# A change to a kernel

A Trainium2 kernel in raw Bass. Each change is traced through the code before it is run; then its result is given, and at the end why.

## The inputs

From the reference program:

~~~python
kernel_name = 'mk_seq_preln_d1_jaxref_r8_2951e1'
_drawn_inputs = setup_inputs
def setup_inputs(seed: int=0):
    np.random.seed(seed)
    _w = jnp.asarray
    def _L0_attn_setup():
        import jax, jax.numpy as jnp
        import numpy as np
        DIM = 128
        HEADS = 16
        DIM_HEAD = 64
        SCALE = 16.0
        EPS = 1e-05
        def layernorm(x, g):
            mean = jnp.mean(x, axis=-1, keepdims=True)
            var = jnp.var(x, axis=-1, keepdims=True)
            return (x - mean) * jax.lax.rsqrt(var + EPS) * g
        def l2norm(t):
            return t / jnp.maximum(jnp.linalg.norm(t, axis=-1, keepdims=True), 1e-12)
        key = jax.random.key(seed)
        ks = jax.random.split(key, 5)
        inner = HEADS * DIM_HEAD
        x = jax.random.normal(ks[0], (2, 256, DIM), dtype=jnp.float32)
        Wq = jax.random.normal(ks[1], (inner, DIM), dtype=jnp.float32) * 0.02
        Wkv = jax.random.normal(ks[2], (2 * DIM_HEAD, DIM), dtype=jnp.float32) * 0.02
        Wout = jax.random.normal(ks[3], (DIM, inner), dtype=jnp.float32) * 0.02
        g1 = jnp.ones((DIM,), dtype=jnp.float32)
        g2 = jnp.ones((DIM,), dtype=jnp.float32)
        return {'x': x, 'g1': g1, 'Wq': Wq, 'Wkv': Wkv, 'Wout': Wout, 'g2': g2}
    _L0_attn_in = _L0_attn_setup()
    def _L0_ffn_setup():
        import jax, jax.numpy as jnp
        import numpy as np
        import math
        N_EXP = 8
        TOP_K = 2
        CAPACITY_FACTOR = 1.25
        def _capacity(num_tokens):
            cap = math.floor(TOP_K * CAPACITY_FACTOR * num_tokens / N_EXP)
            cap += cap % 2
            return int(cap)
        key = jax.random.key(seed)
        k1, k2, k3, k4 = jax.random.split(key, 4)
        B, C, d = (4, 128, 128)
        x = jax.random.normal(k1, (B, C, d), dtype=jnp.float32)
        w_g = jax.random.normal(k2, (d, N_EXP), dtype=jnp.float32) * 0.02
        c_fc = jax.random.normal(k3, (N_EXP, d, 4 * d), dtype=jnp.float32) * 0.02
        c_proj = jax.random.normal(k4, (N_EXP, 4 * d, d), dtype=jnp.float32) * 0.02
        return {'x': x, 'w_g': w_g, 'c_fc': c_fc, 'c_proj': c_proj}
    _L0_ffn_in = _L0_ffn_setup()
    _d = {'L0_attn_x': _L0_attn_in['x'], 'L0_attn_g1': _L0_attn_in['g1'], 'L0_attn_Wq': _L0_attn_in['Wq'], 'L0_attn_Wkv': _L0_attn_in['Wkv'], 'L0_attn_Wout': _L0_attn_in['Wout'], 'L0_attn_g2': _L0_attn_in['g2'], 'L0_ffn_w_g': _L0_ffn_in['w_g'], 'L0_ffn_c_fc': _L0_ffn_in['c_fc'], 'L0_ffn_c_proj': _L0_ffn_in['c_proj']}
    _x0 = _d['L0_attn_x']
    _d['L0_attn_x'] = jax.random.normal(jax.random.fold_in(jax.random.key(seed), 1), (8, 512, 128), dtype=_x0.dtype)
    del _x0
    return _d
def setup_inputs(seed=0):
    import zlib
    import numpy as np
    out = dict(_drawn_inputs(seed))
    spreads = {'L0_attn_g1': (1.0, 0.2), 'L0_attn_g2': (1.0, 0.2)}
    factors = {}
    for name, (base, spread) in spreads.items():
        noise = np.random.default_rng([zlib.crc32(name.encode()), seed]).standard_normal(out[name].shape)
        drawn = base * np.exp(spread * noise) if base else spread * noise
        out[name] = jnp.asarray(drawn.astype(out[name].dtype))
    for name, factor in factors.items():
        out[name] = (out[name] * factor).astype(out[name].dtype)
    return out
~~~

## The kernel

This version passes the check below. Parts that the changes do not touch are left out, as marked.

~~~python
from contextlib import ExitStack
import numpy as np
import concourse.bass as bass
from concourse import mybir
ALU = mybir.AluOpType
ACT = mybir.ActivationFunctionType
F32 = mybir.dt.float32
BF16 = mybir.dt.bfloat16
F32R = mybir.dt.float32r
U32 = mybir.dt.uint32
I32 = mybir.dt.int32
AX_X = mybir.AxisListType.X
P = 128
TOPK = 2
EPS = 1e-5
SCALE = 16.0
CAPACITY_FACTOR = 1.25
A_JOBS = {
    0: [[], [], ["xnT"]],
    1: [["kv"], ["q0"], ["q1"]],
    2: [["q2"], ["q3"], ["q4"]],
    3: [["q5"], ["q6"], ["q7"]],
    4: [[], ["qT0"], ["qT1"]],
    5: [["qT2"], ["qT3"], []],
    6: [[], ["qT4"], ["qT5"]],
    7: [["qT6"], ["kT"], ["qT7"]],
}
Q_SUMS = {2: [0, 1, 2], 3: [3, 4], 4: [5, 6], 5: [7]}
Q_SCALES = {3: (0, {1: [0], 2: [1]}), 4: (0, {0: [2], 1: [3]}), 5: (1, {1: [0], 2: [1]}), 6: (1, {0: [2], 1: [3]})}
ORDER = ["oT6", "xnT", "oT7", "kv", "q0", "q1", "q2", "q3", "q4", "oT0", "q5", "q6", "oT1", "q7", "oT2", "qT0", "qT1",
         "oT3", "qT2", "qT3", "oT4", "x1T", "qT4", "qT5", "oT5", "qT6", "kT", "qT7"]
FIRST_ORDER = ["xnT", "kv"] + [f"q{j}" for j in range(8)] + [f"qT{p}" for p in range(7)] + ["kT", "qT7"]
ROOT_STEPS = 8
def build(nc, x, g1, wqT, wkvT, woT, g2, w_g, c_fc, c_proj, out):
    B, N, D = x.shape
    NT = N // P
    T = B * N
    HD = wqT.shape[1]
    DH = wkvT.shape[1] // 2
    H = HD // DH
    PAIRS = H // 2
    E = w_g.shape[1]
    F = c_fc.shape[2]
    FC = F // P
    CAP = int(TOPK * CAPACITY_FACTOR * T / E)
    CAP += CAP % 2
    CT = CAP // P
    GT = 2
    GR = CT // GT
    ROW = D + 2
    FAR = 1.0e6
    TINY_Q = (1e-12 / SCALE) ** 2
    TINY_K = 1e-24
    PADS = 16
    assert D == P and DH == 64 and NT == 4 and PAIRS == 8 and CT % GT == 0 and E % 2 == 0
    x_t = x.rearrange("b (t p) d -> b p t d", p=P)
    out_t = out.rearrange("b (t p) d -> p (b t) d", p=P)
    fc_t = c_fc
    proj_t = c_proj.rearrange("e (c p) d -> e p c d", p=P)
    dispatch = nc.dram_tensor("dispatch", [E * CAP, ROW], F32, kind="Internal").ap()
    combine = nc.dram_tensor("combine", [TOPK * T, D], F32, kind="Internal").ap()
# ... lines 62 to 65 left out
    with ExitStack() as ctx:
        def sb(name, shape, dt=F32):
            return ctx.enter_context(nc.sbuf_tensor(name, shape, dt))
        def ps(name, shape, dt=F32):
            return ctx.enter_context(nc.psum_tensor(name, shape, dt))
        def sem(name):
            return ctx.enter_context(nc.semaphore(name))
# ... lines 73 to 81 left out
        before = sb("before", [P, P], BF16)
# ... lines 83 to 113 left out
        o_tok = sb("o_tok", [P, 2, NT, 2 * DH])
        oT = sb("oT", [P, PAIRS, N])
        x_res = sb("x_res", [P, NT, D])
        y_tok = sb("y_tok", [P, NT, D])
        yn = sb("yn", [P, NT, D])
# ... lines 119 to 160 left out
        h_ps = [t[:].rearrange("p a (c n) -> p (a c) n", n=GT * P) for t in scores]
        (wq_in, wkv_in, wo_in, wg_in, g_in, init_done, x_loaded, xres_loaded,
         consts_ready, pool_const, memset_ready) = [sem(n) for n in (
            "wq_in", "wkv_in", "wo_in", "wg_in", "g_in", "init_done", "x_loaded", "xres_loaded",
            "consts_ready", "pool_const", "memset_ready")]
        (scores_ready, exp_done, masked, pv_ready, o_normed) = [sem(n) for n in (
            "scores_ready", "exp_done", "masked", "pv_ready", "o_normed")]
        (xn_ready, xnT_ps, xnT_hi_ready, xnT_ready, kv_ps, kv_out, q_ps, q_squared,
         q_summed, q_guarded, q_root, q_normed, k_guarded, k_root, k_normed, kT_ps, kT_hi_ready, kT_ready, qT_ps, qT_hi_ready, qT_ready,
         v_ready, w_hi_ready, w_split) = [sem(n) for n in (
# ... lines 171 to 173 left out
            "qT_ps", "qT_hi_ready", "qT_ready", "v_ready", "w_hi_ready", "w_split")]
        (oT_ps, oT_ready, y_ps, y_copied, y_normed, y_scaled, x1_ready, x1_kept, rows_ready, x1T_ps, x1T_ready, lg_ps,
         lg_ready, gap_ready, gap_exp_ready, mask_ready, rank_ps, rank_out, slots_ready, dispatched) = [sem(n) for n in (
            "oT_ps", "oT_ready", "y_ps", "y_copied", "y_normed", "y_scaled", "x1_ready", "x1_kept", "rows_ready", "x1T_ps",
            "x1T_ready", "lg_ps", "lg_ready", "gap_ready", "gap_exp_ready", "mask_ready", "rank_ps", "rank_out",
            "slots_ready", "dispatched")]
# ... lines 180 to 190 left out
        def bank(job):
            return rotating[ORDER.index(job) % 2]
        def past(n):
            return max(n, 0) if isinstance(n, int) else n
        def batches(eng, run):
            run(0, False, True)
            with eng.Fori(1, B - 1) as b:
                run(b, True, True)
            run(B - 1, True, False)
        def score_blocks(s):
            return {0: [(0, 0, 512, 0)], 1: [(1, 128, 384, 0), (3, 384, 128, 384)], 2: [(2, 256, 256, 0)]}[s]
        def prob_block(jt, it):
            return {0: it * P, 1: 512 + (it - 1) * P, 2: 1024 + (it - 2) * P, 3: 896}[jt]
        W_ITERS = E // 2
        GROUPS = 2 * GR
        def expert_pairs(eng, run):
            run(0)
            with eng.Fori(1, W_ITERS - 1) as m:
                run(m)
            run(W_ITERS - 1)
        comb_a = q_sq[:].rearrange("p a n -> p (a n)").rearrange("p (t d) -> p t d", d=D)
        comb_b = oT[:].rearrange("p a n -> p (a n)").rearrange("p (t d) -> p t d", d=D)
        @block.sync
        def _(sp):
            sp.dma_start(x_in[:], x_t[0]).then_inc(x_loaded, 16)
            sp.dma_start(wkv_in_sb, wkvT).then_inc(wkv_in, 16)
            sp.dma_start(wq_in_sb, wqT).then_inc(wq_in, 16)
            sp.dma_start(x_res[:], x_t[0]).then_inc(xres_loaded, 16)
            sp.dma_start(wo_sb[:], woT.rearrange("(c p) d -> p c d", p=P)).then_inc(wo_in, 16)
            sp.dma_start(wg_sb[:], w_g).then_inc(wg_in, 16)
            sp.wait_ge(memset_ready, 3)
            sp.dma_start(combine_init, zero_rows[:].unsqueeze(1).broadcast_to(
                [P, combine_init.shape[1], 4 * D])).then_inc(init_done, 16)
            def next_x(b):
                sp.wait_ge(xn_ready, past(b))
                sp.dma_start(x_in[:], x_t[b]).then_inc(x_loaded, 16)
            next_x(1)
            with sp.Fori(2, B) as b:
                next_x(b)
                sp.wait_ge(x1_ready, past(b - 1))
                sp.dma_start(x_res[:], x_t[b - 1]).then_inc(xres_loaded, 16)
            sp.wait_ge(x1_ready, past(B - 1))
            sp.dma_start(x_res[:], x_t[B - 1]).then_inc(xres_loaded, 16)
            def expert_loads(m, first):
                for u in range(2):
                    e = m * 2 + u
                    if not first:
                        sp.wait_ge(y2_ps, past(GROUPS * (m - 1) + GR * (u + 1)))
                    sp.dma_start(fc_sb[u][:], fc_t[e]).then_inc(w_loaded[u], 16)
                    sp.dma_start(proj_sb[u][:], proj_t[e]).then_inc(w_loaded[u], 16)
                    if first and u == 0:
                        sp.wait_ge(dispatched, PADS + 128 * B)
                    if not first:
                        sp.wait_ge(y2_ready, past(GROUPS * (m - 1) + GR * (u + 1)))
                    sp.dma_start(xt[u][:], dispatch_e[e]).then_inc(xt_loaded[u], 16)
            expert_loads(0, True)
            with sp.Fori(1, W_ITERS) as m:
                expert_loads(m, False)
            for i in range(2):
                sp.wait_ge(sent[i], 16 * GT * W_ITERS * GR)
            for c in range(4):
                t0 = c * 8
                sp.dma_start(comb_a[:, t0:t0 + 8, :], combine_k[0][:, t0:t0 + 8, :]).then_inc(comb_loaded[c], 16)
                sp.dma_start(comb_b[:, t0:t0 + 8, :], combine_k[1][:, t0:t0 + 8, :]).then_inc(comb_loaded[c], 16)
            for c in range(4):
                t0 = c * 8
                sp.wait_ge(out_ready, c + 1)
                sp.dma_start(out_t[:, t0:t0 + 8, :], x1_all[:, t0:t0 + 8, :]).then_inc(stored, 16)
            sp.wait_ge(stored, 64)
        @block.gpsimd
        def _(pool):
            nc.gpsimd.dma_start(g1_col[:], g1.rearrange("(p o) -> p o", o=1)).then_inc(g_in, 16)
            nc.gpsimd.dma_start(g2_row[:], g2.rearrange("(o d) -> o d", o=1).broadcast_to([P, D])).then_inc(g_in, 16)
            nc.gpsimd.memset(ident[:], 0.0).then_inc(pool_const, 1)
            nc.gpsimd.memset(before[:], 1.0).then_inc(pool_const, 1)
            nc.gpsimd.memset(ones[:], 1.0).then_inc(pool_const, 1)
            nc.gpsimd.iota(e_down[:], pattern=[[0, NT], [-1, E]], base=E, channel_multiplier=0,
                           allow_small_or_imprecise_dtypes=True).then_inc(pool_const, 1)
            nc.gpsimd.iota(token_id[:], pattern=[[P, NT]], base=0, channel_multiplier=1,
                           allow_small_or_imprecise_dtypes=True).then_inc(pool_const, 1)
            nc.gpsimd.memset(minus_half[:], -0.5).then_inc(pool_const, 1)
            pool.wait_ge(pool_const, 6)
            nc.gpsimd.affine_select(out=ident[:], in_=ident[:], compare_op=ALU.not_equal, fill=1.0, base=0,
                                    pattern=[[-1, P]], channel_multiplier=1).then_inc(consts_ready, 1)
            nc.gpsimd.affine_select(out=before[:], in_=before[:], compare_op=ALU.is_gt, fill=0.0, base=0,
                                    pattern=[[1, P]], channel_multiplier=-1).then_inc(consts_ready, 1)
            def keys_norm(n):
                pool.wait_ge(k_guarded, n + 1)
                nc.gpsimd.tensor_tensor(k_rn[:], k_ss[:], minus_half[:], ALU.pow).then_inc(k_root, 1)
                pool.wait_ge(k_root, n + 1)
                for a in range(2):
                    last = nc.gpsimd.tensor_tensor(k_two[:, :, a, :], kv_sb[:, :, 0:DH],
                                                   k_rn[:].unsqueeze(2).broadcast_to([P, NT, DH]), ALU.mult)
                last.then_inc(k_normed, 1)
            def keep_x1(b):
                pool.wait_ge(rows_ready, b + 1)
                nc.gpsimd.tensor_copy(x1_all[:, bass.ds(b * NT, NT), :], yn[:])
                nc.gpsimd.tensor_copy(rows[:, :, 1, 0:D], rows[:, :, 0, 0:D]).then_inc(x1_kept, 1)
            def q_scale(n, half, its):
                pool.wait_ge(q_root, ROOT_STEPS * (2 * n + half + 1))
                for it in its:
                    q = q_tok[:, it, half * 512:half * 512 + 512].rearrange("p (h d) -> p h d", d=DH)
                    nc.gpsimd.tensor_tensor(q, q, q_unit[:, half, it, :].unsqueeze(2).broadcast_to([P, 8, DH]),
                                            ALU.mult).then_inc(q_normed, 1)
            def causal(b, p, s):
                pool.wait_ge(exp_done, 24 * b + 3 * p + s + 1)
                pool.sem_inc(waits_apart, 1)
                for jt, i0, n, c in score_blocks(s):
                    v = probs[:, p % 2, :, 512 * s + c:512 * s + c + P]
                    last = nc.gpsimd.affine_select(out=v, in_=v, compare_op=ALU.is_ge, fill=0.0, base=0,
                                                   pattern=[[0, 2], [1, P]], channel_multiplier=-1)
                last.then_inc(masked, 1)
            def dispatch_rows(b, parts):
                for i in parts:
                    if i == 0:
                        pool.wait_ge(slots_ready, b + 1)
                        pool.wait_ge(x1_kept, b + 1)
                        pool.wait_ge(dispatched, PADS + 128 * b)
                        pool.sem_inc(waits_apart, 1)
                    k, it = 1 - i // NT, i % NT
                    pool.indirect_dma_start(
                        out=dispatch, out_offset=bass.IndirectOffsetOnAxis(ap=slot_u[:, it, k:k + 1], axis=0),
                        in_=rows[:, it, k, :], in_offset=None, bounds_check=E * CAP - 1,
                        oob_is_err=False).then_inc(dispatched, 16)
            pool.wait_ge(memset_ready, 4)
            pool.dma_start(dispatch_init, pad_rows[:].rearrange("p q r -> p (q r)").unsqueeze(1).broadcast_to(
                [P, dispatch_init.shape[1], 4 * ROW])).then_inc(dispatched, 16)
            keys_norm(0)
            for half in range(2):
                q_scale(0, half, range(NT))
            def run(b, has_rows, has_next):
                for p in range(PAIRS):
                    for s in range(3):
                        causal(b, p, s)
                        if has_next and p == 2 and s == 2:
                            keys_norm(b + 1)
                        if has_next and p in Q_SCALES and s in Q_SCALES[p][1]:
                            q_scale(b + 1, Q_SCALES[p][0], Q_SCALES[p][1][s])
                        if p == 6 and s == 1 and not (isinstance(b, int) and b == 0):
                            keep_x1(b - 1)
                        if has_rows and 3 * p + s < TOPK * NT:
                            dispatch_rows(b - 2, [3 * p + s])
            run(0, False, True)
            run(1, False, True)
            with pool.Fori(2, B - 1) as b:
                run(b, True, True)
            run(B - 1, True, False)
            dispatch_rows(B - 2, range(TOPK * NT))
            keep_x1(B - 1)
            dispatch_rows(B - 1, range(TOPK * NT))
            pool.wait_ge(init_done, 16)
            def groups(m):
                for u in range(2):
                    pool.wait_ge(dest_ready, 2 * m + u + 1)
                    pool.sem_inc(waits_apart, 1)
                    for r in range(GR):
                        k = GR * u + r
                        pool.wait_ge(y2_ready, GROUPS * m + k + 1)
                        pool.sem_inc(waits_apart, 1)
                        for i in range(GT):
                            t = GT * r + i
                            pool.indirect_dma_start(
                                out=combine, out_offset=bass.IndirectOffsetOnAxis(ap=dest_u[u][:, t:t + 1], axis=0),
                                in_=y_sb[:, k % 2, i, :], in_offset=None, bounds_check=TOPK * T - 1,
                                oob_is_err=False).then_inc(sent[k % 2], 16)
            expert_pairs(pool, groups)
            for i in range(2):
                pool.wait_ge(sent[i], 16 * GT * W_ITERS * GR)
        @block.scalar
        def _(act):
            def q_copy(n, j):
                half, it = divmod(j, NT)
                act.wait_ge(q_ps, 8 * n + j + 1)
                act.wait_ge(qT_ps, past(8 * n))
                act.wait_ge(q_summed, past(8 * n))
                src = bank(f"q{j}")
                nc.scalar.copy(q_tok[:, it, half * 512:half * 512 + 512], src[:])
                nc.scalar.activation(q_sq[:, j, :], src[:], ACT.Square).then_inc(q_squared, 1)
            def qT_copy(n, p):
                act.wait_ge(qT_ps, 8 * n + p + 1)
                src = bank(f"qT{p}")
                nc.scalar.copy(qT[0:DH, p, 0, :], src[0:DH, :])
                nc.scalar.copy(qT[DH:P, p, 1, :], src[DH:P, :]).then_inc(qT_hi_ready, 1)
            def oT_copy(b, p):
                act.wait_ge(oT_ps, 8 * b + p + 1)
                if p == 0:
                    act.wait_ge(y_ps, past(NT * b))
                nc.scalar.copy(oT[:, p, :], bank(f"oT{p}")[:]).then_inc(oT_ready, 1)
            def jobs(n, p, place):
                for job in A_JOBS[p][place] if p in A_JOBS else []:
                    if job.startswith("qT"):
                        qT_copy(n, int(job[2:]))
                    elif job.startswith("q"):
                        q_copy(n, int(job[1:]))
            def exp(b, p, s):
                act.wait_ge(scores_ready, 24 * b + 3 * p + s + 1)
                act.wait_ge(pv_ready, past(16 * b + 2 * (p - 1)))
                n = (512, 512, 256)[s]
                c = 512 * s
                slot = (p + s) % 2
                nc.scalar.activation(probs[:, p % 2, :, c:c + n], scores[slot][:, :, 0:n], ACT.Exp,
                                     scale=SCALE).then_inc(exp_done, 1)
            def gap_exponential(b):
                act.wait_ge(gap_ready, b + 1)
                nc.scalar.activation(gap_exp[:], gap[:], ACT.Exp).then_inc(gap_exp_ready, 1)
            for j in range(8):
                q_copy(0, j)
            for p in range(PAIRS):
                qT_copy(0, p)
            def run(b, has_prev, has_next):
                for p in range(PAIRS):
                    exp(b, p, 0)
                    exp(b, p, 1)
                    if p < 2 and has_prev:
                        oT_copy(b - 1, p + 6)
                    if p >= 3:
                        oT_copy(b, 0 if p == 3 else p - 2)
                    if has_next:
                        jobs(b + 1, p, 0)
                    exp(b, p, 2)
                    if has_next:
                        jobs(b + 1, p, 1)
                    if p == 3:
                        oT_copy(b, 1)
                    if has_next:
                        jobs(b + 1, p, 2)
                    if p == 6 and has_prev:
                        gap_exponential(b - 1)
            batches(act, run)
            oT_copy(B - 1, 6)
            oT_copy(B - 1, 7)
            gap_exponential(B - 1)
            def groups(m):
                for k in range(GROUPS):
                    g = GROUPS * m + k
                    act.wait_ge(h_ready, g + 1)
                    act.wait_ge(y2_ps, past(g - 1))
                    nc.scalar.activation(hT[:, k % 2], h_ps[k % 2], ACT.Gelu).then_inc(gelu_done, 1)
            expert_pairs(act, groups)
        @block.tensor
        def _(pe):
            def scores_step(b, p, s):
                g = 24 * b + 3 * p + s
                pe.wait_ge(exp_done, past(g - 1))
                if s == 0:
                    pe.wait_ge(qT_ready, 8 * b + p + 1)
                    if p == 0:
                        pe.wait_ge(kT_ready, b + 1)
                slot = scores[(p + s) % 2]
                for jt, i0, n, c in score_blocks(s):
                    for k_part in (kT_hi, kT_lo):
                        for head in range(2):
                            last = nc.tensor.matmul(slot[:, head, c:c + n], k_part[:, jt * P:jt * P + P],
                                                    qT[:, p, head, i0:i0 + n], start=(k_part is kT_hi),
                                                    stop=(k_part is kT_lo))
                last.then_inc(scores_ready, 1)
            def values(b, p, head, extra=None):
                h = 16 * b + 2 * p + head
                pe.wait_ge(o_normed, past(h - 1))
                if extra is not None:
                    extra()
                pe.wait_ge(masked, 24 * b + 3 * p + 3)
                if p == 0:
                    pe.wait_ge(v_ready, b + 1)
                for it in range(NT):
                    for jt in range(it + 1):
                        c = prob_block(jt, it)
                        last = nc.tensor.matmul(pv_v[head][:, it, :], probs[:, p % 2, head, c:c + P],
                                                v_one[:, jt, :], start=(jt == 0), stop=(jt == it))
                last.then_inc(pv_ready, 1)
            def evacuated(job, n):
                for name, done in (("oT", oT_ready), ("qT", qT_ready), ("x1T", x1T_ready), ("xnT", xnT_ready),
                                   ("kv", kv_out), ("kT", kT_ready), ("q", q_squared)):
                    if job.startswith(name):
                        of_eight = name in ("oT", "qT", "q")
                        return done, (8 * n + int(job[len(name):]) + 1 if of_eight else n + 1)
            def batch_of(job, b):
                return b - 1 if job in ("oT6", "oT7", "x1T") else b if job.startswith("oT") else b + 1
            def bank_user(job, b, has_prev, has_next):
                at = ORDER.index(job)
                for other in reversed(ORDER[at % 2:at:2]):
                    if other in ("oT6", "oT7", "x1T"):
                        there = has_prev
                    else:
                        there = other.startswith("oT") or has_next
                    if there:
                        return evacuated(other, batch_of(other, b))
                return evacuated(ORDER[-2 + at % 2], b)
            def first_bank_user(job):
                before = [o for o in FIRST_ORDER[:FIRST_ORDER.index(job)] if bank(o) is bank(job)]
                return evacuated(before[-1], 0) if before else None
            def transposes_in(tile_of, dst):
                for it in range(NT):
                    last = nc.tensor.transpose(dst[:, it * P:it * P + P], tile_of(it), ident[:])
                return last
            def a_job(n, job, free):
                dst = bank(job)
                if free is not None:
                    pe.wait_ge(*free)
                if job == "xnT":
                    pe.wait_ge(xn_ready, n + 1)
                    transposes_in(lambda it: xn[:, it, :], dst).then_inc(xnT_ps, 1)
                elif job == "kv":
                    pe.wait_ge(xnT_ready, n + 1)
                    for it in range(NT):
                        tile = slice(it * P, it * P + P)
                        nc.tensor.matmul(dst[:, tile], xnT_hi[:, tile], wkv_hi[:], start=True, stop=False)
                        nc.tensor.matmul(dst[:, tile], xnT_hi[:, tile], wkv_lo[:], start=False, stop=False)
                        last = nc.tensor.matmul(dst[:, tile], xnT_lo[:, tile], wkv_hi[:], start=False, stop=True)
                    last.then_inc(kv_ps, 1)
                elif job == "kT":
                    pe.wait_ge(k_normed, n + 1)
                    transposes_in(lambda it: k_two[:, it].rearrange("p a d -> p (a d)"), dst).then_inc(kT_ps, 1)
                elif job.startswith("qT"):
                    p = int(job[2:])
                    pe.wait_ge(q_normed, 8 * n + (4 if p < 4 else 8))
                    transposes_in(lambda it: q_tok[:, it, p * P:p * P + P], dst).then_inc(qT_ps, 1)
                else:
                    half, it = divmod(int(job[1:]), NT)
                    tile, heads = slice(it * P, it * P + P), slice(half * 512, half * 512 + 512)
                    nc.tensor.matmul(dst[:], xnT_hi[:, tile], wq_hi[:, heads], start=True, stop=False)
                    nc.tensor.matmul(dst[:], xnT_hi[:, tile], wq_lo[:, heads], start=False, stop=False)
                    nc.tensor.matmul(dst[:], xnT_lo[:, tile], wq_hi[:, heads],
                                     start=False, stop=True).then_inc(q_ps, 1)
            def o_transposes(b, p, free):
                pe.wait_ge(o_normed, 16 * b + 2 * p + 2)
                pe.wait_ge(*free)
                transposes_in(lambda it: o_tok[:, p % 2, it, :], bank(f"oT{p}")).then_inc(oT_ps, 1)
            def out_projection(b, it):
                pe.wait_ge(oT_ready, 8 * b + 8)
                for c in range(PAIRS):
                    last = nc.tensor.matmul(pv[(it + 1) % 2][:, y_cols], oT[:, c, it * P:it * P + P],
                                            wo_sb[:, c, :], start=(c == 0), stop=(c == PAIRS - 1))
                last.then_inc(y_ps, 1)
            def x1_transposes(b, free):
                pe.wait_ge(rows_ready, b + 1)
                pe.wait_ge(*free)
                transposes_in(lambda it: rows[:, it, 0, 0:D], bank("x1T")).then_inc(x1T_ps, 1)
            def router(b):
                pe.wait_ge(x1T_ready, b + 1)
                for it in range(NT):
                    last = nc.tensor.matmul(pv[1][:, 384 + it * E:384 + it * E + E], x1T[:, it * P:it * P + P],
                                            wg_sb[:], start=True, stop=True)
                last.then_inc(lg_ps, 1)
            def ranks(b):
                pe.wait_ge(mask_ready, b + 1)
                W2 = TOPK * E
                m = mask[:].rearrange("p t k e -> p t (k e)")
                for it in range(NT + 1):
                    for jt in range(min(it + 1, NT)):
                        last = nc.tensor.matmul(pv[1][:, 384 + it * W2:384 + it * W2 + W2],
                                                before[:] if jt == it else ones[:], m[:, jt, :],
                                                start=(jt == 0), stop=(jt == min(it, NT - 1)))
                last.then_inc(rank_ps, 1)
            pe.wait_ge(consts_ready, 2)
            for job in FIRST_ORDER:
                if job == "kv":
                    pe.wait_ge(w_split, 2)
                a_job(0, job, first_bank_user(job))
            pe.wait_ge(wo_in, 16)
            pe.wait_ge(wg_in, 16)
            def run(b, has_prev, has_next):
                for p in range(PAIRS):
                    pb, pp = (b, p - 1) if p >= 1 else (b - 1, 7)
                    has_values = p >= 1 or has_prev
                    def jobs(place):
                        if has_next and p in A_JOBS:
                            for job in A_JOBS[p][place]:
                                a_job(b + 1, job, bank_user(job, b, has_prev, has_next))
                    def free(job):
                        return bank_user(job, b, has_prev, has_next)
                    scores_step(b, p, 0)
                    if p < 2 and has_prev:
                        o_transposes(b - 1, p + 6, free(f"oT{p + 6}"))
                    if p >= 4:
                        o_transposes(b, p - 2, free(f"oT{p - 2}"))
                    scores_step(b, p, 1)
                    if has_values:
                        project = has_prev and p in (2, 3)
                        values(pb, pp, 0, (lambda: out_projection(b - 1, 2 * p - 3)) if project else None)
                    if p == 3:
                        o_transposes(b, 0, free("oT0"))
                    if p == 6 and has_prev:
                        x1_transposes(b - 1, free("x1T"))
                    jobs(0)
                    scores_step(b, p, 2)
                    jobs(1)
                    if has_values:
                        extra = None
                        if has_prev:
                            extra = {1: lambda: out_projection(b - 1, 0), 2: lambda: out_projection(b - 1, 2),
                                     6: lambda: router(b - 1), 7: lambda: ranks(b - 1)}.get(p)
                        values(pb, pp, 1, extra)
                    if p == 3:
                        o_transposes(b, 1, free("oT1"))
                    jobs(2)
            batches(pe, run)
            b = B - 1
            o_transposes(b, 6, evacuated("oT5", b))
            values(b, 7, 0)
            values(b, 7, 1)
            o_transposes(b, 7, evacuated("oT6", b))
            for it in range(NT):
                if it < 2:
                    pe.wait_ge(o_normed, 16 * b + 16)
                else:
                    pe.wait_ge(y_copied, NT * b + it - 1)
# ... lines 598 to 603 left out
            def transposes(m, k):
                u, r = divmod(k, GR)
                if r == 0:
                    pe.wait_ge(xt_loaded[u], 16 * (m + 1))
                pe.wait_ge(xtT_ready, past(GROUPS * m + k - 1))
                for i in range(GT):
                    last = nc.tensor.transpose(banks[k % 2][:, i * P:i * P + P], xt[u][:, GT * r + i, 0:D], ident[:])
                last.then_inc(xtT_ps, 1)
            def up(m, k):
# ... lines 613 to 616 left out
                pe.wait_ge(xtT_ready, g + 1)
                pe.wait_ge(gelu_done, past(g - 1))
                for c in range(FC):
                    last = nc.tensor.matmul(h_ps[k % 2][:, c, :], fc_sb[u][:, c * P:c * P + P], xtT[:, k % 2, :],
                                            start=True, stop=True)
                last.then_inc(h_ready, 1)
            def down(m, k):
                u = k // GR
                g = GROUPS * m + k
                pe.wait_ge(gelu_done, g + 1)
                pe.wait_ge(y2_ready, past(g - 1))
                for i in range(GT):
                    for c in range(FC):
                        last = nc.tensor.matmul(pv[k % 2][:, i * P:i * P + P], hT[:, k % 2, c, i * P:i * P + P],
                                                proj_sb[u][:, c, :], start=(c == 0), stop=(c == FC - 1))
                last.then_inc(y2_ps, 1)
# ... lines 633 to 651 left out
        def _(dve):
# ... lines 653 to 671 left out
            MOMENT_STEPS = 3 + ROOT_STEPS
# ... lines 673 to 685 left out
            def normalise(src, dst, mv, rstd, done):
                for it in range(NT):
                    last = v.tensor_scalar(dst(it), src[:, it, :], mv[:, it, 0:1], rstd[:, it:it + 1],
                                           ALU.subtract, ALU.mult)
                last.then_inc(done, 1)
            def input_norms(n):
                dve.wait_ge(x_loaded, 16 * (n + 1))
                dve.wait_ge(xnT_ps, past(n))
                moments(x_in, ln_stats, ln_mv, ln_var, ln_rstd, ln_tmp, ln_step, MOMENT_STEPS * n, 1.0 + EPS, EPS * EPS)
                normalise(x_in, lambda it: xn[:, it, :], ln_mv, ln_rstd, xn_ready)
            def a_job(n, job):
                if job == "xnT":
                    dve.wait_ge(xnT_ps, n + 1)
                    dve.wait_ge(q_ps, past(8 * n))
                    v.tensor_scalar(xnT_hi[:], bank(job)[:], g1_col[:, 0:1], None, ALU.mult).then_inc(xnT_hi_ready, 1)
                    dve.wait_ge(xnT_hi_ready, n + 1)
                    v.scalar_tensor_tensor(out=xnT_lo[:], in0=bank(job)[:], scalar=g1_col[:, 0:1],
                                           in1=xnT_hi[:].bitcast(F32), op0=ALU.mult,
                                           op1=ALU.subtract).then_inc(xnT_ready, 1)
                elif job == "kv":
                    dve.wait_ge(kv_ps, n + 1)
                    dve.wait_ge(kT_ps, past(n))
                    v.tensor_copy(kv_sb[:].rearrange("p t d -> p (t d)"), bank(job)[:]).then_inc(kv_out, 1)
                elif job == "kT":
                    dve.wait_ge(kT_ps, n + 1)
                    dve.wait_ge(scores_ready, past(24 * n))
                    v.tensor_copy(kT_hi[:], bank(job)[:]).then_inc(kT_hi_ready, 1)
                    dve.wait_ge(kT_hi_ready, n + 1)
                    v.tensor_tensor(kT_lo[:], bank(job)[:], kT_hi[:].bitcast(F32), ALU.subtract).then_inc(kT_ready, 1)
                elif job.startswith("qT"):
                    p = int(job[2:])
                    dve.wait_ge(qT_hi_ready, 8 * n + p + 1)
                    v.tensor_tensor(qT[DH:P, p, 0, :], bank(job)[0:DH, :], qT[0:DH, p, 0, :].bitcast(F32), ALU.subtract)
                    v.tensor_tensor(qT[0:DH, p, 1, :], bank(job)[DH:P, :], qT[DH:P, p, 1, :].bitcast(F32),
                                    ALU.subtract).then_inc(qT_ready, 1)
            def key_sums(n):
                dve.wait_ge(kv_out, n + 1)
                v.tensor_tensor(k_sq[:], kv_sb[:, :, 0:DH], kv_sb[:, :, 0:DH], ALU.mult).then_inc(k_step, 1)
                dve.wait_ge(k_step, 2 * n + 1)
                v.tensor_reduce(k_ss[:], k_sq[:], AX_X, ALU.add).then_inc(k_step, 1)
                dve.wait_ge(k_step, 2 * n + 2)
                v.tensor_scalar(k_ss[:], k_ss[:], TINY_K, None, ALU.max).then_inc(k_guarded, 1)
            def q_sums(n, js):
                for j in js:
                    half, it = divmod(j, NT)
                    dve.wait_ge(q_squared, 8 * n + j + 1)
                    v.tensor_reduce(q_ss[:, half, it, :], q_sq[:, j, :].rearrange("p (h d) -> p h d", d=DH),
                                    AX_X, ALU.add).then_inc(q_summed, 1)
                    if it == NT - 1:
                        dve.wait_ge(q_summed, 8 * n + j + 1)
                        v.tensor_scalar(q_ss[:, half], q_ss[:, half], TINY_Q, None, ALU.max).then_inc(q_guarded, 1)
                        dve.wait_ge(q_guarded, 2 * n + half + 1)
                        dve.wait_ge(q_normed, past(8 * n + NT * (half - 1)))
                        flat = [a.rearrange("p t h -> p (t h)") for a in (q_ss[:, half], q_unit[:, half], q_tmp[:])]
                        inverse_root(*flat, q_root, ROOT_STEPS * (2 * n + half))
            def values_in(b):
                dve.wait_ge(pv_ready, past(16 * b))
                v.tensor_copy(v_one[:, :, 0:DH], kv_sb[:, :, DH:2 * DH]).then_inc(v_ready, 1)
            def o_norm(b, p, head):
                h = 16 * b + 2 * p + head
                dve.wait_ge(pv_ready, h + 1)
                dve.wait_ge(oT_ps, past(8 * b + p - 1))
                v.reciprocal(rsum[:, head, :].unsqueeze(2), pv_v[head][:, :, DH:DH + 1]).then_inc(rs_step, 1)
                dve.wait_ge(rs_step, h + 1)
                v.tensor_tensor(o_tok[:, p % 2, :, head * DH:head * DH + DH], pv_v[head][:, :, 0:DH],
                                rsum[:, head, :].unsqueeze(2).broadcast_to([P, NT, DH]), ALU.mult).then_inc(o_normed, 1)
            def y_copy(b, it):
                dve.wait_ge(y_ps, NT * b + it + 1)
                v.tensor_copy(y_tok[:, it, :], pv[(it + 1) % 2][:, y_cols]).then_inc(y_copied, 1)
            C_STEPS = 2 * MOMENT_STEPS
            def y_moments(b):
                dve.wait_ge(y_copied, NT * b + NT)
                moments(y_tok, c_stats, c_mv, c_var, c_rstd, c_tmp, c_step, C_STEPS * b)
            def x1_from_y(b):
                dve.wait_ge(xres_loaded, 16 * (b + 1))
                dve.wait_ge(x1_kept, past(b))
                normalise(y_tok, lambda it: yn[:, it, :], c_mv, c_rstd, y_normed)
                dve.wait_ge(y_normed, b + 1)
                v.tensor_tensor(yn[:], yn[:], g2_row[:].unsqueeze(1).broadcast_to([P, NT, D]),
                                ALU.mult).then_inc(y_scaled, 1)
                dve.wait_ge(y_scaled, b + 1)
                v.tensor_tensor(yn[:], yn[:], x_res[:], ALU.add).then_inc(x1_ready, 1)
            def x1_moments(b):
                dve.wait_ge(x1_ready, b + 1)
                moments(yn, c_stats, c_mv, c_var, c_rstd, c_tmp, c_step, C_STEPS * b + MOMENT_STEPS)
            def x1_norms(b):
                dve.wait_ge(dispatched, PADS + 128 * b)
                normalise(yn, lambda it: rows[:, it, 0, 0:D], c_mv, c_rstd, rows_ready)
            def x1T_copy(b):
                dve.wait_ge(x1T_ps, b + 1)
                v.tensor_copy(x1T[:], bank("x1T")[:]).then_inc(x1T_ready, 1)
            def logits_out(b):
                dve.wait_ge(lg_ps, b + 1)
                v.tensor_copy(logits[:].rearrange("p t e -> p (t e)"), pv[1][:, lg_cols]).then_inc(lg_ready, 1)
# ... lines 780 to 822 left out
            def slots(b):
                at = 8 * b
                v.tensor_scalar(token_id[:], token_id[:], float(N), None, ALU.add)
                v.tensor_tensor(rank[:].rearrange("p t k e -> p t (k e)"), rank[:].rearrange("p t k e -> p t (k e)"),
                                mask[:].rearrange("p t k e -> p t (k e)"), ALU.mult).then_inc(rank_step, 1)
                dve.wait_ge(rank_step, at + 2)
                dve.wait_ge(rank_out, b + 2)
                v.tensor_tensor(first_sel[:], mask[:, :, 1, :],
                                count[:, 0, :].unsqueeze(1).broadcast_to([P, NT, E]), ALU.mult).then_inc(rank_step, 1)
                dve.wait_ge(rank_step, at + 3)
                v.tensor_reduce(rank_sel[:].rearrange("p t k -> p (t k)"), rank[:].rearrange("p t k e -> p (t k) e"),
                                AX_X, ALU.add)
                v.tensor_reduce(first_cnt[:], first_sel[:], AX_X, ALU.add).then_inc(rank_step, 1)
                dve.wait_ge(rank_step, at + 4)
                v.tensor_scalar(over[:, :, 0], rank_sel[:, :, 0], float(CAP), FAR, ALU.is_ge, ALU.mult)
                v.tensor_tensor(place[:, :, 1], rank_sel[:, :, 1], first_cnt[:], ALU.add).then_inc(rank_step, 1)
                dve.wait_ge(rank_step, at + 5)
                v.tensor_scalar(over[:, :, 1], place[:, :, 1], float(CAP), FAR, ALU.is_ge, ALU.mult)
                v.scalar_tensor_tensor(out=slot_f[:, :, 0], in0=pick[:, 0, :], scalar=-float(CAP),
                                       in1=rank_sel[:, :, 0], op0=ALU.mult, op1=ALU.add)
                v.scalar_tensor_tensor(out=slot_f[:, :, 1], in0=pick[:, 1, :], scalar=-float(CAP),
                                       in1=rank_sel[:, :, 1], op0=ALU.mult, op1=ALU.subtract).then_inc(rank_step, 1)
                dve.wait_ge(rank_step, at + 6)
                v.tensor_scalar(slot_f[:, :, 0], slot_f[:, :, 0], float(E * CAP), None, ALU.add)
                v.tensor_scalar(slot_f[:, :, 1], slot_f[:, :, 1], float(E * CAP + CAP - 1), None, ALU.add).then_inc(rank_step, 1)
                dve.wait_ge(rank_step, at + 7)
                v.tensor_tensor(slot_f[:], slot_f[:], over[:], ALU.add).then_inc(rank_step, 1)
                dve.wait_ge(rank_step, at + 8)
                v.tensor_copy(slot_u[:], slot_f[:]).then_inc(slots_ready, 1)
            v.memset(zero_rows[:], 0.0).then_inc(memset_ready, 1)
            v.memset(pad_rows[:, :, 0:D + 1], 0.0).then_inc(memset_ready, 1)
            v.memset(pad_rows[:, :, D + 1:ROW], FAR).then_inc(memset_ready, 1)
            v.memset(count[:], 0.0).then_inc(rank_out, 1)
            v.memset(v_one[:, :, DH:DH + 1], 1.0).then_inc(memset_ready, 1)
            dve.wait_ge(memset_ready, 4)
            dve.wait_ge(rank_out, 1)
            dve.wait_ge(g_in, 32)
            dve.wait_ge(consts_ready, 2)
            input_norms(0)
            dve.wait_ge(wkv_in, 16)
            v.tensor_copy(wkv_hi[:], wkv_in_sb).then_inc(w_hi_ready, 1)
            dve.wait_ge(w_hi_ready, 1)
            v.tensor_tensor(wkv_lo[:], wkv_in_sb, wkv_hi[:].bitcast(F32), ALU.subtract).then_inc(w_split, 1)
            dve.wait_ge(wq_in, 16)
            v.tensor_copy(wq_hi[:], wq_in_sb).then_inc(w_hi_ready, 1)
            dve.wait_ge(w_hi_ready, 2)
            v.tensor_tensor(wq_lo[:], wq_in_sb, wq_hi[:].bitcast(F32), ALU.subtract).then_inc(w_split, 1)
            a_job(0, "xnT")
            a_job(0, "kv")
            key_sums(0)
            q_sums(0, [0, 1, 2, 3])
            q_sums(0, [4, 5, 6, 7])
            for job in FIRST_ORDER[10:]:
                a_job(0, job)
            def run(b, has_prev, has_next):
                for p in range(PAIRS):
                    pb, pp = (b, p - 1) if p >= 1 else (b - 1, 7)
                    has_values = p >= 1 or has_prev
                    def jobs(place):
                        if has_next and p in A_JOBS:
                            for job in A_JOBS[p][place]:
                                a_job(b + 1, job)
                    if p == 0 and has_next:
                        input_norms(b + 1)
                    if has_prev and p == 6:
                        x1_norms(b - 1)
                    if has_prev and p in (2, 3):
                        dve.wait_ge(pv_ready, 16 * pb + 2 * pp + 1)
                        y_copy(b - 1, 2 * p - 3)
                    if has_values:
                        o_norm(pb, pp, 0)
                    if has_prev and p == 6:
                        x1T_copy(b - 1)
                    jobs(0)
                    if has_next:
                        q_sums(b + 1, Q_SUMS.get(p, []))
                    if has_prev and p == 4:
                        x1_from_y(b - 1)
                    jobs(1)
                    if has_prev and p in (1, 2, 6, 7):
                        dve.wait_ge(pv_ready, 16 * pb + 2 * pp + 2)
                    if has_prev and p in (1, 2):
                        y_copy(b - 1, 2 * p - 2)
                    if has_prev and p == 6:
                        logits_out(b - 1)
                    if has_prev and p == 7:
                        ranks_out(b - 1)
                    if has_values:
                        o_norm(pb, pp, 1)
                    if p == 0:
                        values_in(b)
                    if p == 1 and has_next:
                        key_sums(b + 1)
                    if has_prev and p == 3:
                        y_moments(b - 1)
                    if has_prev and p == 5:
                        x1_moments(b - 1)
                    if has_prev and p == 6:
                        choose(b - 1)
                    jobs(2)
                    if has_prev and p == 7:
                        slots(b - 1)
            batches(dve, run)
            b = B - 1
            o_norm(b, 7, 0)
            o_norm(b, 7, 1)
            for it in range(NT):
                y_copy(b, it)
            y_moments(b)
            x1_from_y(b)
            x1_moments(b)
            x1_norms(b)
            x1T_copy(b)
            logits_out(b)
            choose(b)
            ranks_out(b)
            slots(b)
            banks = rotating
            def xtT_copy(m, k):
                g = GROUPS * m + k
                u, r = divmod(k, GR)
                if r == 0:
                    dve.wait_ge(xt_loaded[u], 16 * (m + 1))
                    if not (isinstance(m, int) and m == 0):
                        for i in range(2):
                            dve.wait_ge(sent[i], past(16 * GT * (GR * (m - 1) + (GR * (u + 1) + 1 - i) // 2)))
                    v.tensor_copy(dest_u[u][:], xt[u][:, :, D + 1]).then_inc(dest_ready, 1)
                dve.wait_ge(xtT_ps, g + 1)
                dve.wait_ge(h_ready, past(g - 1))
                v.tensor_copy(xtT[:, k % 2, :], banks[k % 2][:, 0:GT * P]).then_inc(xtT_ready, 1)
            def weigh(m, k):
                g = GROUPS * m + k
                u, r = divmod(k, GR)
                dve.wait_ge(y2_ps, g + 1)
                dve.wait_ge(sent[k % 2], 16 * GT * (GR * m + k // 2))
                for i in range(GT):
                    t = GT * r + i
                    last = v.tensor_scalar(y_sb[:, k % 2, i, :], pv[k % 2][:, i * P:i * P + P],
                                           xt[u][:, t, D:D + 1], None, ALU.mult)
                last.then_inc(y2_ready, 1)
# ... lines 963 to 986 left out
def kernel(L0_attn_x, L0_attn_g1, L0_attn_Wq, L0_attn_Wkv, L0_attn_Wout, L0_attn_g2, L0_ffn_w_g, L0_ffn_c_fc,
           L0_ffn_c_proj):
    import concourse.bacc as bacc
    from concourse.bass_utils import run_bass_kernel_spmd
    arrays = {
# ... lines 992 to 1000 left out
    }
    nc = bacc.Bacc("TRN2", target_bir_lowering=False, num_devices=1)
    args = [nc.dram_tensor(n, a.shape, mybir.dt.from_np(a.dtype), kind="ExternalInput").ap() for n, a in arrays.items()]
    out = nc.dram_tensor("out", arrays["x"].shape, F32, kind="ExternalOutput").ap()
# ... lines 1005 to 1008 left out
~~~

## The check

Each version is built for the chip and then run in the instruction-level simulator with its race detector on. The run must end, and the outputs must be finite and agree with the reference within bounds. A version can fail by a data race, a semaphore race, a deadlock, NaN or inf, wrong values, a read of memory that it has not written, or a refusal by the build. The simulator fills memory that was never written with NaN and refuses most reads of bytes that still belong to an earlier tile. The race detector takes semaphore waits and drains, with what follows from them, as order. Queue order serves between TensorE's matmuls and transposes, except in the row-tile case below; on another engine it does not order a compute instruction's write after an earlier compute instruction's read, whatever the distance. It also counts as data races, when nothing orders them, two engines on one PSUM bank and 32-partition quadrant, reads included; two matmuls from different row tiles of one tiling mode into one bank and quadrant; and two Pool instructions in which different Q7 cores both read or both write the same 16 partitions, the cores being counted from each operand's start partition. A wait on an engine's compute instruction covers its earlier compute instructions. Most reads of SBUF or PSUM bytes last written under another tensor's name are refused, padding included.

## Change 1, to the kernel above

~~~diff
--- before.py
+++ after.py
@@ -25,8 +25,8 @@
     6: [[], ["qT4"], ["qT5"]],
     7: [["qT6"], ["kT"], ["qT7"]],
 }
-Q_SUMS = {2: [0, 1, 2], 3: [3, 4], 4: [5, 6], 5: [7]}
-Q_SCALES = {3: (0, {1: [0], 2: [1]}), 4: (0, {0: [2], 1: [3]}), 5: (1, {1: [0], 2: [1]}), 6: (1, {0: [2], 1: [3]})}
+Q_SUMS = {2: [0, 1, 2], 3: [3, 4], 4: [5, 6, 7]}
+Q_SCALES = {3: (0, {1: [0], 2: [1]}), 4: (0, {0: [2], 1: [3]}), 5: (1, {0: [0], 1: [1], 2: [2]}), 6: (1, {0: [3]})}
 ORDER = ["oT6", "xnT", "oT7", "kv", "q0", "q1", "q2", "q3", "q4", "oT0", "q5", "q6", "oT1", "q7", "oT2", "qT0", "qT1",
          "oT3", "qT2", "qT3", "oT4", "x1T", "qT4", "qT5", "oT5", "qT6", "kT", "qT7"]
 FIRST_ORDER = ["xnT", "kv"] + [f"q{j}" for j in range(8)] + [f"qT{p}" for p in range(7)] + ["kT", "qT7"]
@@ -560,16 +560,16 @@
                     def free(job):
                         return bank_user(job, b, has_prev, has_next)
                     scores_step(b, p, 0)
-                    if p < 2 and has_prev:
-                        o_transposes(b - 1, p + 6, free(f"oT{p + 6}"))
-                    if p >= 4:
-                        o_transposes(b, p - 2, free(f"oT{p - 2}"))
                     scores_step(b, p, 1)
                     if has_values:
                         project = has_prev and p in (2, 3)
                         values(pb, pp, 0, (lambda: out_projection(b - 1, 2 * p - 3)) if project else None)
+                    if p < 2 and has_prev:
+                        o_transposes(b - 1, p + 6, free(f"oT{p + 6}"))
                     if p == 3:
                         o_transposes(b, 0, free("oT0"))
+                    if p >= 4:
+                        o_transposes(b, p - 2, free(f"oT{p - 2}"))
                     if p == 6 and has_prev:
                         x1_transposes(b - 1, free("x1T"))
                     jobs(0)
@@ -874,7 +874,8 @@
             q_sums(0, [4, 5, 6, 7])
             for job in FIRST_ORDER[10:]:
                 a_job(0, job)
-            def run(b, has_prev, has_next):
+            input_norms(1)
+            def run(b, has_prev, has_next, has_next_two):
                 for p in range(PAIRS):
                     pb, pp = (b, p - 1) if p >= 1 else (b - 1, 7)
                     has_values = p >= 1 or has_prev
@@ -882,8 +883,6 @@
                         if has_next and p in A_JOBS:
                             for job in A_JOBS[p][place]:
                                 a_job(b + 1, job)
-                    if p == 0 and has_next:
-                        input_norms(b + 1)
                     if has_prev and p == 6:
                         x1_norms(b - 1)
                     if has_prev and p in (2, 3):
@@ -896,8 +895,6 @@
                     jobs(0)
                     if has_next:
                         q_sums(b + 1, Q_SUMS.get(p, []))
-                    if has_prev and p == 4:
-                        x1_from_y(b - 1)
                     jobs(1)
                     if has_prev and p in (1, 2, 6, 7):
                         dve.wait_ge(pv_ready, 16 * pb + 2 * pp + 2)
@@ -913,8 +910,12 @@
                         values_in(b)
                     if p == 1 and has_next:
                         key_sums(b + 1)
+                    if p == 2 and has_next_two:
+                        input_norms(b + 2)
                     if has_prev and p == 3:
                         y_moments(b - 1)
+                    if has_prev and p == 4:
+                        x1_from_y(b - 1)
                     if has_prev and p == 5:
                         x1_moments(b - 1)
                     if has_prev and p == 6:
@@ -922,7 +923,11 @@
                     jobs(2)
                     if has_prev and p == 7:
                         slots(b - 1)
-            batches(dve, run)
+            run(0, False, True, True)
+            with dve.Fori(1, B - 2) as b:
+                run(b, True, True, True)
+            run(B - 2, True, True, False)
+            run(B - 1, True, False, False)
             b = B - 1
             o_norm(b, 7, 0)
             o_norm(b, 7, 1)
~~~

### Trace

1. The diff, hunk by hunk.
 - Tables: q7's sum moves from p=5 to p=4. Half 1's pool scaling becomes p=5 s=0,1,2 for tiles 0,1,2 and p=6 s=0 for tile 3. Touches q_ss, q_unit, q_tok, q_root, q_normed.
 - PE `run`: oT6/oT7 (p<2) and oT2..oT5 (p>=4) move from between scores 0 and 1 to after `values(pb, pp, 0)`. Touches the rotating banks, o_tok, oT_ps.
 - DVE before the batches: `input_norms(1)` is added, and `run` gains `has_next_two`. Touches x_in, xn, ln_*, xn_ready.
 - DVE `run`: `input_norms(b + 1)` at p=0 is removed.
 - DVE `run`: `x1_from_y(b - 1)` leaves its place after the sums of p=4.
 - DVE `run`: `input_norms(b + 2)` is added at p=2 and `x1_from_y(b - 1)` reappears at p=4 after o_norm head 1.
 - Batch driver: run(0), Fori(1, B-2), run(B-2), run(B-1), with B=8.

2. Sums. q7 is issued by PE at p=3 place 2 and squared by ACT at p=3 place 2. DVE at p=4 waits `q_squared, 8 * n + j + 1` = 8n+8. Does that squaring need something from DVE at p=4? ACT's preceding `oT_copy(b, 1)` needs oT1, which PE transposes at p=3 after o_normed 16b+4, and DVE gives that at p=2. PE's q7 also needs q6's squaring, earlier on ACT. No cycle arises. The guard `q_normed, past(8 * n + NT * (half - 1))` is 8n for half 1, meaning that the previous batch's scaling is over, so q_unit[:, 1] is free.

3. Scales. The tiles for half 1 are 0,1,2,3, each once, so q_normed still gains 8 per batch. The first waits for `q_root` at 8*(2n+2), which DVE gives at p=4, while pool is at p=5 s=0. DVE at p=4 first needs values(b,3,0), hence masked 24b+12, which pool gave at p=3 s=2. PE's qT4 at p=6 place 1 waits for q_normed 8n+8; pool supplies the last after causal(b,6,0), which needs only exp(b,6,0). This closes. The writes to q_tok follow q_root, which follows q_squared, issued on ACT after the q_tok copy; a wait on an engine's compute instruction covers its earlier compute instructions.

4. PE order against ORDER. New sequence: p=0 oT6, xnT; p=1 oT7, kv, q0, q1; p=2 q2, q3, q4; p=3 oT0, q5, q6, oT1, q7; p=4 oT2, qT0, qT1; p=5 oT3, qT2, qT3; p=6 oT4, x1T, qT4, qT5; p=7 oT5, qT6, kT, qT7. This equals ORDER item by item, so the alternation of the two banks and `bank_user` stay valid.

5. Can the later o_transposes starve o_norm? In stage p DVE runs o_norm(b, p-1, 0), which waits for `oT_ps, past(8 * b + p - 1)` with its own p, that is 8b+p-2 in stage numbers. At stage 4 this is 8b+2, satisfied by oT1 at the end of stage 3. At stage 7 it is 8b+5, satisfied by oT4 in stage 6. At stage 1 it is 8b-1, satisfied by oT6 in stage 0; at stage 2 it is 8b, satisfied by oT7. `values(…, 0)` waits for o_normed h-1, from the previous pair. ACT's oT_copy of each moved transpose comes before exp(b,p,2), and the masks that values(pp,0) needs are only those of the previous pair. No cycle here.

6. Buffer side of `input_norms(b + 2)`. It writes xn after `xnT_ps, past(n)` = b+2, reached by PE's xnT(b+1) at p=0 place 2 of batch b. At p=2 that is in the past. PE's xnT in batch b needs xn_ready b+2, supplied by input_norms(b+1) in batch b-1, or by `input_norms(1)` for b=0. The n values run 0, 1, then 2 in batch 0, 3..7 in batches 1..5; run(B-2) and run(B-1) skip it. ln_step's base MOMENT_STEPS*n stays in sequence, although `moments` itself is partly left out.

7. Supply side: who loads x_in for n? DVE waits for `x_loaded, 16 * (n + 1)`. The sync queue is not in the diff:
 - x_t[0] gives 16; `next_x(1)` waits for xn_ready 1 and gives 32.
 - Fori b=2: waits for xn_ready 2, loads x_t[2], giving 48. Then `sp.wait_ge(x1_ready, past(b - 1))` waits for x1_ready 1 and loads x_res with x_t[1].
 - Fori b=3: waits for xn_ready 3, loads x_t[3], giving 64.

8. Trips of DVE against that queue.
 - Before the batches: input_norms(1) needs 32. Sync has it after xn_ready 1. xn_ready becomes 2.
 - Batch 0, p=2: input_norms(2) needs 48. Sync's b=2 load needs xn_ready 2, present. xn_ready becomes 3. Sync now stands at x1_ready >= 1.
 - Batch 1, p=2: input_norms(3) needs x_loaded 64. That load belongs to sync's b=3 trip, behind the wait for x1_ready 1.

9. Can x1_ready reach 1 before then? Its increment is the last line of `x1_from_y`. For batch 0 that is called in batch 1 as `x1_from_y(b - 1)` under `has_prev and p == 4`. In batch 0 has_prev is False. So DVE at batch 1, p=2 waits for sync, and sync waits for DVE at batch 1, p=4. DVE executes its own waits in program order, and sync likewise.

10. Could another increment break it? The printed increments of x_loaded are only the first load and `next_x`, at 16 each; 48 is the ceiling while sync is held. x_res's load goes to xres_loaded. In the version before, input_norms(2) stood at batch 1 p=0 and needed only 48, and input_norms(3) stood at batch 2 p=0, after x1_ready 1 from batch 1. The old lookahead thus fitted the sync order; one batch earlier does not. The Trainium skill's page on debugging hangs names an unsatisfiable set of semaphore waits as a usual cause at kernel level.

11. Remaining place: `x1_from_y` after o_norm(b,3,1) at p=4. It waits for xres_loaded 16*b for batch b-1, x1_kept b-1 from pool in the previous batch, and its own steps. x1_moments at p=5 follows. Nothing in this move alone breaks.

12. Weighing. Steps 2 to 6 show no race ahead of the stall: xn and x_in are guarded by xnT_ps, x_loaded and xn_ready. The cycle in steps 8 and 9 is independent of timing and arises in batch 1, pair 2, on every schedule. PE, ACT and pool then run out of DVE results and stop. The forecast is a deadlock between the DVE wait for x_loaded 64 and the sync wait for x1_ready 1.

Verdict before the run: it deadlocks (chance of passing: 2 in 100).

### Result

The version deadlocked.

~~~text
DeadlockException: Deadlock detected!
simulate(): machine quiescent with 7 timeline(s) still parked — deadlock:
  Core 0: DVE waits for SP, SP waits for DVE.
  The program has branches, so an instruction said to be still to come may never run.
  Core 0: DVE is stuck at I-4795 (EventSemaphore, just before kernel.py:675): x_loaded (Sem106) is 48 and must be >= 64. SP I-72 (DMACopy, kernel.py:226) adds 16 on each pass of its loop, and SP is stuck in that loop at I-6360.
  Core 0: SP is stuck at I-6360 (FusedRegOps, just before kernel.py:231): x1_ready (Sem146) is 0 and must be >= 1. DVE I-5054 (TensorTensor, kernel.py:767) would add 1, but comes 136 instructions after I-4795, where DVE is stuck; 3 more instructions would add to it.
  Core 0: ACT is stuck at I-1462 (TensorCopy, kernel.py:378): oT_ps (Sem140) is 10 and must be >= 11. PE I-2420 (Matmult, kernel.py:484) adds 1 on each pass of its loop, and PE is stuck in that loop at I-2768; 17 more instructions would add to it.
  Core 0: PE is stuck at I-2768 (EventSemaphore, just before kernel.py:458): o_normed (Sem115) is 20 and must be >= 21. DVE I-4691 (TensorTensor, kernel.py:750) adds 1 on each pass of its loop, and DVE is stuck in that loop at I-4795; 49 more instructions would add to it.
  Core 0: PL is stuck at I-332 (TensorTensor, kernel.py:293): q_root (Sem126) is 32 and must be >= 40. DVE I-4877 (TensorScalarPtr, kernel.py:655) would add 1, but comes 44 instructions after I-4795, where DVE is stuck; 31 more instructions would add to it.
~~~

## Trying a fix

Steps 8 and 9 found it: x_loaded 48 of 64 is `input_norms(3)` in batch 1, pair 2; x1_ready 0 of 1 is SP's residual wait. Residual k must follow `next_x(k + 2)`, restoring the lookahead without undoing it; the ACT, PE and PL waits are consequences.

~~~diff
--- before.py
+++ after.py
@@ -226,10 +226,12 @@
                 sp.dma_start(x_in[:], x_t[b]).then_inc(x_loaded, 16)
             next_x(1)
-            with sp.Fori(2, B) as b:
+            next_x(2)
+            with sp.Fori(3, B) as b:
                 next_x(b)
-                sp.wait_ge(x1_ready, past(b - 1))
-                sp.dma_start(x_res[:], x_t[b - 1]).then_inc(xres_loaded, 16)
-            sp.wait_ge(x1_ready, past(B - 1))
-            sp.dma_start(x_res[:], x_t[B - 1]).then_inc(xres_loaded, 16)
+                sp.wait_ge(x1_ready, past(b - 2))
+                sp.dma_start(x_res[:], x_t[b - 2]).then_inc(xres_loaded, 16)
+            for b in range(B - 2, B):
+                sp.wait_ge(x1_ready, past(b))
+                sp.dma_start(x_res[:], x_t[b]).then_inc(xres_loaded, 16)
             def expert_loads(m, first):
                 for u in range(2):
~~~

With B=8, x loads 1 to 7 and residual loads 1 to 7 each remain once. Load 3 now precedes the wait for x1_ready 1; load k+3 follows x1_ready k, given in batch k pair 4, before its use in batch k+1 pair 2. Both buffers keep their guards. A fault hidden behind the stall in the moved transposes or sums is the remaining risk, but their recounted waits close, so passing is likely. Chance of passing: 88 in 100.

The patched version passed the check.

The run confirms that this order of loads ends the deadlock and that the rest of the change passes; nothing ran on a chip. The patch cures the fault. "Residual k must follow" holds only while both loads share SP's queue. Load k+3 stays behind x1_ready k, although `xn_ready` frees x_in earlier. Issuing `next_x(3)` before the loop, pairing `next_x(b)` with residual b-3 from b=4 and leaving residuals B-3 to B-1 for after the loop would lift that (not run).

## Why change 1 failed

Each queue meets its waits in program order, as the code shows; the Trainium skill's DMA page adds that a DMA's semaphore wait is held on the issuing sequencer. Before the change, `input_norms(n)` stood at p=0 of batch n-1, from n=3 on after the `x1_ready` increment that DVE gives in batch n-2, and loads 1 and 2 precede every `x1_ready` wait, so its load was never held behind a wait that DVE had still to serve. A chip would hang too (not run).

The trace in hindsight. The forecast was right; steps 7 to 9 decided it, and the message confirms the pair of waits. It also settles step 10's doubt about another increment: it names only SP's looped DMA as adding to x_loaded. The other engines were parked behind DVE, as step 12 expected. Step 6 relied on `moments` for the ln_step count and calls it partly left out; no line of its definition is printed. The cycle does not depend on it.

To carry over. When a consumer is moved earlier, follow the queue that supplies its buffer and check, for every wait standing before that load, whether its increment comes only after the consumer's own wait, on the consumer's queue or through another engine.
